# A change to a kernel

A Trainium2 kernel in raw Bass. Each change is traced through the code before it is run; then its result is given, and at the end why.

## The inputs

From the reference program:

~~~python
kernel_name = 'mk_sandwich_d1_jaxref_r2_48c96b'
~~~

The reference program's inputs, by name, type and shape:

~~~text
L0_attn_r: float32 [8, 2048, 512]
L0_attn_B_re: float32 [64]
L0_attn_B_im: float32 [64]
L0_attn_C_re: float32 [512, 64]
L0_attn_C_im: float32 [512, 64]
L0_attn_P_re: float32 [64]
L0_attn_P_im: float32 [64]
L0_attn_Q_re: float32 [64]
L0_attn_Q_im: float32 [64]
L0_attn_diag_re: float32 [64]
L0_attn_diag_im: float32 [64]
L0_attn_step: float32 [1]
L0_attn_D: float32 [1]
L0_ffn_wf: float32 [512, 512]
L0_ffn_uf: float32 [512, 512]
L0_ffn_bf: float32 [512]
L0_ffn_wi: float32 [512, 512]
L0_ffn_ui: float32 [512, 512]
L0_ffn_bi: float32 [512]
L0_ffn_wc: float32 [512, 512]
L0_ffn_uc: float32 [512, 512]
L0_ffn_bc: float32 [512]
L0_ffn_wo: float32 [512, 512]
L0_ffn_uo: float32 [512, 512]
L0_ffn_bo: float32 [512]
L0_ffn_in_c: float32 [512]
~~~

## The kernel

This version passes the check below. Parts that the changes do not touch are left out, as marked.

~~~python
import numpy as np
import concourse.bass as bass
from concourse import mybir
from contextlib import ExitStack
F32 = mybir.dt.float32
F16 = mybir.dt.float16
I32 = mybir.dt.int32
ALU = mybir.AluOpType
ACT = mybir.ActivationFunctionType
AX = mybir.AxisListType
MUL, ADD, SUB, MAX = ALU.mult, ALU.add, ALU.subtract, ALU.max
L, B, H, N = 2048, 8, 512, 64
NK = 16
G = 32
NG = H // G
# ... lines 16 to 30 left out
SM_END = SM_MH + 1
PARTS = [(0, 0), (0, 1), (1, 0)]
TERMS = [(kt, lw, lx) for kt in range(4) for lw, lx in PARTS]
class Engine:
# ... lines 35 to 37 left out
    def wait_ge(self, sem, value):
        if value > self.met.get(sem.name, 0):
            self.e.wait_ge(sem, value)
            self.met[sem.name] = value
class Chain:
    def __init__(self, engine, sems, name):
        self.engine, self.sems, self.name = engine, sems, name
        self.last, self.count = None, {}
    def __call__(self, name=None):
        if self.last:
            self.engine.wait_ge(self.sems[self.last], self.count[self.last])
        self.last = name or self.name
        self.count[self.last] = self.count.get(self.last, 0) + 1
        return self.engine.e
# ... lines 52 to 70 stand in the diff
    return NP * g + max(i for i, p in enumerate(PIECES) if p[0] == k) + 1
def weight_steps(i):
    at = {j: [] for j in range(-1, 16)}
    def steps(n, places):
# ... lines 75 to 78 left out
        else:
            names = [("load", 0)] + [("cut", f) for f in range(4)] + [("cut2", f) for f in range(4)]
        for j, (name, f) in zip(places, names):
            at[j].append((name, n, f))
# ... lines 83 to 97 left out
def prep_schedule():
    at, todo = {}, []
    for i in range(64):
        if i % 2 == 0 and i // 2 + 1 < NU:
            q = i // 2 + 1
            todo = [[] for _ in range(8)]
            for r, first in enumerate((0, 1, 3, 4)):
                for d, stage in enumerate(("stat", "add", "norm", "part")):
                    todo[first + d].insert(0, (stage, 4 * q + r))
        for m in range(4):
            at[i, m] = []
            for _ in range(2 if i == 1 else 1 if i or m >= 2 else 0):
# ... lines 110 to 115 left out
def s4_lstm_program(nc, x, xr, xg, wts, cst, small, four, out):
    ctx = ExitStack()
    with ctx:
        big = ctx.enter_context(nc.sbuf_tensor("big", [128, WORDS], F32))
        bank = [ctx.enter_context(nc.psum_tensor(f"bank{i}", [128, 512], F32)) for i in range(8)]
# ... lines 121 to 131 stand in the diff
        for i in range(R1):
            s[f"xl{i}"] = ctx.enter_context(nc.semaphore(f"s_xl{i}"))
        top = [0]
        def take(n):
            a = top[0]
            top[0] += n
            assert top[0] <= WORDS, top[0]
            return big[:, a:a + n]
# ... lines 140 to 143 left out
        sm = take(SM_END)
        invS = take(4)
        inc16 = take(4).bitcast(F16).rearrange("p (l m) -> p l m", l=2)
        ident = sm[:, SM_ID:SM_ID + 128]
        one = sm[:, SM_ONE:SM_ONE + 128]
        mhalf = sm[:, SM_MH:SM_MH + 1]
        top[0] += -top[0] % 8
# ... lines 151 to 162 stand in the diff
            return take(4096).bitcast(F16).rearrange("p (l h t) -> p l h t", l=2, h=G)
        def turns16():
            return take(2048).rearrange("p (h t) -> p h t", h=16)
# ... lines 166 to 180 stand in the diff
        Y = [take(4096).rearrange("p (k b h) -> p k b h", k=16, b=8) for _ in range(2)]
        win_at = top[0]
        win = take(2048)
        wout = take(2048).bitcast(F16).rearrange("p (l n) -> p l n", l=2)
        mx = take(12)
        scl = take(16).rearrange("p (r n) -> p r n", r=2)
        top[0] = conv0
        Fo = take(16 * 2 * 128).rearrange("p (k f s) -> p k f s", k=16, f=2)
        xt = [take(4096).rearrange("p (b h) -> p b h", b=8) for _ in range(3)]
        st6 = take(8 * 6 * 2).rearrange("p (i b s) -> p i b s", i=2, b=8)
        q1, q2, q3 = (take(1024).rearrange("p (k n) -> p k n", k=16) for _ in range(3))
        EL = take(2048).rearrange("p (k n) -> p k n", k=16)
        KL = take(2048).rearrange("p (k n) -> p k n", k=16)
# ... lines 194 to 200 stand in the diff
        CF = take(4)
        hc = take(6)
        Er2 = take(256).rearrange("p (a n) -> p a n", a=2)
        EE = [take(256).rearrange("p (a n) -> p a n", a=2) for _ in range(2)]
        LT = take(512).rearrange("p (a n) -> p a n", a=4)
        OE = take(512).rearrange("p (a f s) -> p a f s", a=2, f=2)
        V = take(128)
        Cst = take(512)
        Gs = take(128)
        dg = take(8)
        sums = take(32).rearrange("p (i r c) -> p i r c", i=2, r=4)
        waste = take(512)
        PB = sm[:, SM_PB:SM_PB + 520].rearrange("p (r n) -> p r n", r=8)
# ... lines 214 to 217 left out
        cosl = sm[:, SM_COS:SM_COS + 16]
        sinl = sm[:, SM_SIN:SM_SIN + 16]
        dmod = sm[:, SM_DM:SM_DM + 64]
# ... lines 221 to 237 left out
        W = [big[:, a:a + 2048].bitcast(F16).rearrange("p (l k o) -> p l k o", l=2, k=4) for a in w_at]
# ... lines 239 to 252 left out
        xs16 = [find(512).bitcast(F16).rearrange("p (l h) -> p l h", l=2) for _ in range(NX)]
        stt_ = [find(8) for _ in range(4)]
        x2T += [find(1024).bitcast(F16).rearrange("p (l k t) -> p l k t", l=2, k=4) for _ in range(R - 3)]
        x1 += [find(1024).rearrange("p (c h) -> p c h", c=2) for _ in range(R1 - 2)]
        cf = find(1024).rearrange("p (m t) -> p m t", m=4)
        cb = [find(1024).bitcast(F16).rearrange("p (l m t) -> p l m t", l=2, m=4) for _ in range(2)]
        cu = find(1024).rearrange("p (c o) -> p c o", c=2)
        hp = [find(512) for _ in range(3)]
        ho = [find(512) for _ in range(2)]
        sth = [find(8) for _ in range(3)]
        bias0 = find(12).rearrange("p (g m) -> p g m", g=3)
        inv = [invS[:, g:g + 1] for g in range(4)]
        bias = sm[:, SM_BIAS:SM_BIAS + 12].rearrange("p (g m) -> p g m", g=3)
        in_c = sm[:, SM_INC:SM_INC + 4]
        bo = sm[:, SM_BO:SM_BO + 512]
# ... lines 268 to 271 left out
        def sync_program(e):
            w = Engine(e)
            def load_x(k):
                if k >= 3:
                    w.wait_ge(s["rows"], k - 2)
                    w.wait_ge(s["sqs"], k - 2)
                e.dma_start(xt[k % 3], xv[k]).then_inc(s[f"xt{k % 3}"], 16)
            def load_u(n):
# ... lines 280 to 288 stand in the diff
                if n >= 3:
                    w.wait_ge(s["cv"], 16 * (n - 3) + 16)
                src = bass.AP(kpad, (g * G + 16 * f) * 256, [[1, 128], [256, 16], [1, 128]])
                e.dma_start(T[n % 3], src).then_inc(s[f"T{n % 3}"], 16)
            def store_y(g):
                w.wait_ge(s["gl"], 8 * g + 8)
                e.dma_start(yd[g], Y[g % 2]).then_inc(s[f"y{g % 2}"], 16)
            def load_W(n, sem, value):
                w.wait_ge(s[sem], value)
                w.wait_ge(s["wd"], 16 * (n + 1))
                e.dma_start(W[n], wd[n]).then_inc(s[f"W{n}"], 16)
            e.dma_start(sm, small).then_inc(s["sm"], 16)
            load_x(0)
            e.dma_start(Cst, cst).then_inc(s["cst"], 16)
            load_x(1)
            e.dma_start(Fo, four).then_inc(s["four"], 16)
            load_x(2)
            for n in range(3):
                load_u(n)
            for k in range(16):
                if k + 3 < 16:
                    load_x(k + 3)
                if k == 11:
                    w.wait_ge(s["kparts"], 1)
                    e.dma_start(kpad.ap().rearrange("(m p) s -> p m s", p=128), Kw.rearrange("p (m s) -> p m s", m=4)).then_inc(s["kp"], 16)
                if k in (6, 9, 13, 15):
                    load_u((6, 9, 13, 15).index(k) + 3)
# ... lines 316 to 322 stand in the diff
            w.wait_ge(s["mv"], 16)
            for i in range(1, NG + 1):
                tasks = weight_steps(i)
                def weights(j):
                    for step, n, f in tasks[j]:
# ... lines 328 to 331 left out
                                w.wait_ge(s[sem], value)
                            e.dma_start(win, wts[m]).then_inc(s["w"], 16)
                        if step == "cut2" and f == 3:
# ... lines 335 to 340 stand in the diff
                if i < NG:
                    load_T(i, 0)
# ... lines 343 to 355 stand in the diff
                        load_T(i, 1)
                    weights(j)
            def load_x1(i):
# ... lines 359 to 361 left out
                w.wait_ge(s["cv"], G * (NG - 1))
                src = x[i % 8, 256 * j:256 * j + 256, :].rearrange("(c s) h -> s c h", c=2)
                e.dma_start(x1[i % R1], src).then_inc(s[f"xl{i % R1}"], 16)
            def load_y(q, c):
                j, b0, k = q // 4, 2 * (q % 4), 2 * q + c
                src = yd[:, :, 2 * j + c, b0:b0 + 2, :].rearrange("g t b h -> t g b h")
                if q == 0:
                    w.wait_ge(s["y0"], 16 * 7)
                    w.wait_ge(s["y1"], 16 * 7)
                    w.wait_ge(s["cv"], G * (NG - 1))
# ... lines 372 to 394 left out
            w.wait_ge(s["cv"], G * NG)
            w.wait_ge(s["y0"], 16 * 8)
            w.wait_ge(s["y1"], 16 * 8)
# ... lines 398 to 431 left out
            w.wait_ge(s["wd"], 16 * 8)
            w.wait_ge(s["kp"], 16)
        def pool_program(e):
            w = Engine(e)
            c = Chain(w, s, "pl")
            def cmul(orr, oi, ar, ai, br_, bi_, w1, w2, name=None):
                c().tensor_tensor(w1, ar, br_, MUL).then_inc(s["pl"], 1)
                c().tensor_tensor(w2, ai, bi_, MUL).then_inc(s["pl"], 1)
                c().tensor_tensor(orr, w1, w2, SUB).then_inc(s["pl"], 1)
# ... lines 441 to 447 left out
            w.wait_ge(s["sm"], 16)
            c().tensor_scalar(tau, sm[:, SM_STEP:SM_STEP + 1], 1e-6, None, MAX).then_inc(s["pl"], 1)
# ... lines 450 to 496 left out
            w.wait_ge(s["cst"], 16)
# ... lines 498 to 500 left out
            for o_, (wr, wi) in enumerate(((QBr, QBi), (QPr, QPi))):
# ... lines 502 to 505 left out
            for o_, (wr, wi) in enumerate(((Br, Bi), (Pr, Pi))):
# ... lines 507 to 513 left out
                for f, (p_, q_) in enumerate(((ha, hb), (hn, ha))):
                    scaled(LT[:, 2 * o_ + f, 0:64], dmod, p_)
                    scaled(LT[:, 2 * o_ + f, 64:128], dmod, q_, "fac" if o_ and f else None)
            def power(k):
                w.wait_ge(s["as_"], k + 1)
                c().tensor_copy(Ak[:, k, 0, :], As[:, k, :]).then_inc(s["pl"], 1)
# ... lines 520 to 529 stand in the diff
                e.tensor_tensor(ug, ug, st(1), MUL).then_inc(s["nrm"], 1)
            for k in range(16):
                w.wait_ge(s["aggr"], k + 1)
# ... lines 533 to 540 left out
                if k == 8:
                    w.wait_ge(s["KL"], 1)
                    c("kw").memset(Kw, 0.0).then_inc(s["kw"], 1)
                if k % 4 == 3 and k < 15:
                    norm(k // 4)
                if k in (12, 14):
# ... lines 547 to 558 stand in the diff
                    w.wait_ge(s["ag1"], n + 1)
                    e.tensor_scalar(st[:, 7:8], st[:, 7:8], EPS, None, ADD).then_inc(s["r1e"], 1)
                    w.wait_ge(s["r1e"], n + 1)
                    e.tensor_tensor(st[:, 7:8], st[:, 7:8], mhalf, ALU.pow).then_inc(s["r1"], 1)
                if stage == "add":
                    w.wait_ge(s["ag2"], n + 1)
                    e.tensor_scalar(st[:, 7:8], st[:, 7:8], EPS, None, ADD).then_inc(s["r2e"], 1)
                    w.wait_ge(s["r2e"], n + 1)
                    e.tensor_tensor(st[:, 7:8], st[:, 7:8], mhalf, ALU.pow).then_inc(s["r2"], 1)
            def head(j, n):
                for step, t in head_steps(n):
                    if step == "stat":
                        o = 16 * j + t
                        st = sth[o % 3]
                        w.wait_ge(s["hag"], o + 1)
                        e.tensor_scalar(st[:, 7:8], st[:, 7:8], EPS, None, ADD).then_inc(s["rhe"], 1)
                        w.wait_ge(s["rhe"], o + 1)
                        e.tensor_tensor(st[:, 7:8], st[:, 7:8], mhalf, ALU.pow).then_inc(s["rh"], 1)
# ... lines 577 to 592 left out
        def act_program(e):
# ... lines 594 to 599 left out
            for q in range(4):
                bk = bank[6 + q % 2]
                w.wait_ge(s["E"], q + 1)
                e.activation(ET[:, 4 * q:4 * q + 4, :], bk[:, :].rearrange("p (k n) -> p k n", k=4), ACT.Copy).then_inc(s["ET"], 1)
            def total(k, b, NB):
                w.wait_ge(s[f"xt{k % 3}"], 16 * (k // 3 + 1))
                c().activation(waste, xt[k % 3][:, b, :], ACT.Copy, accum_out=sums[:, k % 2, 0, b - NB:b - NB + 1]).then_inc(s["ac"], 1)
            def mean(k, NB):
                i = k % 2
                c().activation(sums[:, i, 1, 0:8 - NB], sums[:, i, 0, 0:8 - NB], ACT.Copy, scale=-1.0 / H).then_inc(s["ac"], 1)
                c().activation(mvk[:, k, NB:8, 0], sums[:, i, 0, 0:8 - NB], ACT.Copy, scale=1.0 / H).then_inc(s["ac"], 1)
# ... lines 611 to 615 left out
            def state(n):
                g, k = divmod(n, 15)
                Xg = X[g % 2].rearrange("p k l h b -> p k l (h b)")
                if k:
                    w.wait_ge(s["st"], 14 * g + k)
                else:
                    w.wait_ge(s["stin"], g + 1)
                if g >= 2:
                    w.wait_ge(s["cv"], G * (g - 1))
                e.activation(Xg[:, k, 0], bS[n % 2][:, 0:256], ACT.Copy, scale=BACK).then_inc(s["sthi"], 1)
            def outm(g, i):
# ... lines 627 to 629 left out
                lo = 0 if k < 0 else wide
                o = bM[n % 2][:, 0:(h1 - h0) * wide].rearrange("p (h t) -> p h t", t=wide)
                w.wait_ge(s["om"], n + 1)
# ... lines 633 to 647 stand in the diff
                    j = 3 * (k - 12)
                    state(j)
                    outm(0, j)
# ... lines 651 to 665 left out
                c("var").activation(mvk[:, k, NB:8, 1], sums[:, k % 2, 2, 0:8 - NB], ACT.Copy, scale=1.0 / H).then_inc(s["var"], 1)
                if k == 4:
                    w.wait_ge(s["inv0"], 1)
                    e.activation(OE[:, 0].rearrange("p f s -> p (f s)"), bank[6][:, 0:256], ACT.Copy).then_inc(s["OE0"], 1)
                if k == 8:
                    w.wait_ge(s["inv1"], 1)
                    e.activation(OE[:, 1].rearrange("p f s -> p (f s)"), bank[7][:, 0:256], ACT.Copy).then_inc(s["OE1"], 1)
                    w.wait_ge(s["V"], 1)
                    e.activation(V, bank[0][:, 0:128], ACT.Copy).then_inc(s["V2"], 1)
                    w.wait_ge(s["Gp"], 1)
                    e.activation(Gs, bank[1][:, 0:128], ACT.Copy).then_inc(s["Gs"], 1)
                if k == 15:
# ... lines 678 to 696 stand in the diff
            w.wait_ge(s["C16"], 1)
            w.wait_ge(s["Gm"], 1)
            w.wait_ge(s["kp"], 16)
            def conv(g, h):
                if h % 4 == 3:
                    n = 8 * g + h // 4
                    w.wait_ge(s["cv"], G * g + h + 1)
# ... lines 704 to 707 left out
                    e.activation(oy, bC[n % NC][:, :].rearrange("p (h c) -> p c h", h=4), ACT.Gelu, scale=scale[:, 8:9]).then_inc(s["gl"], 1)
            for i in range(1, NG + 1):
                tasks = weight_steps(i)
                for j in range(16):
                    if i < NG and j < 15:
                        state(15 * i + j)
                    if i < NG and j < NP:
# ... lines 715 to 723 stand in the diff
                            part = slice(512 * f, 512 * f + 512)
                            w.wait_ge(s["w"], 16 * (n + 1))
                            w.wait_ge(s["w_scl"], g + 1)
                            if m:
                                w.wait_ge(s["wd"], 16 * m)
                            e.activation(wout[:, 0, part], win[:, part], ACT.Copy, scale=scl[:, 1, g:g + 1]).then_inc(s["w_hi"], 1)
            w.wait_ge(s["cv"], G * (NG - 1))
            def part(n):
# ... lines 732 to 735 left out
                e.activation(xs16[n % NX][:, 0, :], x2[n % 2], ACT.Copy).then_inc(s["xhi"], 1)
# ... lines 737 to 740 left out
            w.wait_ge(s["cv"], G * NG)
            w.wait_ge(s["y0"], 16 * 8)
            w.wait_ge(s["y1"], 16 * 8)
# ... lines 744 to 769 left out
        def dve_program(e):
# ... lines 771 to 774 left out
            c().tensor_scalar(nLr, row(Lr), -1.0, None, MUL).then_inc(s["dv"], 1)
            c().tensor_scalar(s2, sinl, it2, None, MUL).then_inc(s["dv"], 1)
            c("dr").tensor_tensor(dr, bc(cosl, 64), bm(nLr, 16), MUL).then_inc(s["dr"], 1)
            c().tensor_tensor(q2, bc(cosl, 64), bm(row(Li), 16), MUL).then_inc(s["dv"], 1)
            c("di").tensor_tensor(di, bc(s2, 64), q2, SUB).then_inc(s["di"], 1)
# ... lines 780 to 783 left out
            c().tensor_tensor(q1, q1, q3, ADD).then_inc(s["dv"], 1)
            c().reciprocal(q1, q1).then_inc(s["dv"], 1)
            c().tensor_tensor(dr, dr, q1, MUL).then_inc(s["dv"], 1)
# ... lines 787 to 793 left out
                c().tensor_tensor(As[:, k, :], E, ident, ADD).then_inc(s["dv"], 1)
# ... lines 795 to 811 left out
            def kappa2():
# ... lines 813 to 817 left out
                    c(name).tensor_tensor(k_, src[:, r, :], cosl, MUL).then_inc(s[name or "dv"], 1)
                c().tensor_scalar(k11r, k11r, 1.0, None, ADD).then_inc(s["dv"], 1)
                c().tensor_tensor(n1, k11r, k11r, MUL).then_inc(s["dv"], 1)
                c().tensor_tensor(n2, k11i, k11i, MUL).then_inc(s["dv"], 1)
                c().tensor_tensor(n1, n1, n2, ADD).then_inc(s["dv"], 1)
                c().reciprocal(n1, n1).then_inc(s["dv"], 1)
                c().tensor_tensor(n2, k10r, k11r, MUL).then_inc(s["dv"], 1)
                c().tensor_tensor(n3, k10i, k11i, MUL).then_inc(s["dv"], 1)
                c().tensor_tensor(n2, n2, n3, ADD).then_inc(s["dv"], 1)
                c().tensor_tensor(kr, n2, n1, MUL).then_inc(s["dv"], 1)
                c().tensor_tensor(n2, k10i, k11r, MUL).then_inc(s["dv"], 1)
                c().tensor_tensor(n3, k10r, k11i, MUL).then_inc(s["dv"], 1)
                c().tensor_tensor(n2, n2, n3, SUB).then_inc(s["dv"], 1)
                c().tensor_tensor(ki, n2, n1, MUL).then_inc(s["dv"], 1)
            def kappa_E():
                kr, ki = kap[:, 11, :], kap[:, 12, :]
                c().tensor_tensor(q1, bc(kr, 64), dr, MUL).then_inc(s["dv"], 1)
                c().tensor_tensor(q2, bc(ki, 64), di, MUL).then_inc(s["dv"], 1)
                w.wait_ge(s["ksum"], 1)
                w.wait_ge(s["inv0"], 1)
                c().tensor_tensor(KL[:, :, 0:64], q1, q2, ADD).then_inc(s["dv"], 1)
                c().tensor_tensor(q1, bc(kr, 64), di, MUL).then_inc(s["dv"], 1)
                c().tensor_tensor(q2, bc(ki, 64), dr, MUL).then_inc(s["dv"], 1)
                c("KL").tensor_tensor(KL[:, :, 64:128], q1, q2, SUB).then_inc(s["KL"], 1)
            def kernel_out():
# ... lines 843 to 845 left out
                c().tensor_copy(Ks, bank[6][:, :].rearrange("p (m s) -> p m s", m=4)).then_inc(s["dv"], 1)
                c().tensor_scalar(Ks[:, :, 0:1], Ks[:, :, 0:1], sm[:, SM_D:SM_D + 1], None, ADD).then_inc(s["dv"], 1)
                c().tensor_reduce(dg[:, 0:1], V, AX.X, MAX, apply_absolute_value=True).then_inc(s["dv"], 1)
                c().tensor_reduce(dg[:, 1:2], Cst, AX.X, MAX, apply_absolute_value=True).then_inc(s["dv"], 1)
                c("kmax").tensor_reduce(dg[:, 2:3], Ks.rearrange("p m s -> p (m s)"), AX.X, MAX, apply_absolute_value=True).then_inc(s["kmax"], 1)
# ... lines 851 to 853 left out
                c().tensor_reduce(m3, bank[7][0:3, 0:128], AX.X, MAX).then_inc(s["dv"], 1)
                c().tensor_scalar(m3, m3, 1e-18, None, MAX).then_inc(s["dv"], 1)
                c().tensor_scalar(m3.bitcast(I32), m3.bitcast(I32), 0x7F800000, None, ALU.bitwise_and).then_inc(s["dv"], 1)
                c("kmx").tensor_scalar(dg[0:3, 4:7], ident[0:3, 0:3], m3, None, MUL).then_inc(s["kmx"], 1)
            def kernel_parts():
                v, rv, rk, y, m = (scale[:, i:i + 1] for i in (0, 3, 5, 6, 7))
                w.wait_ge(s["kdg"], 2)
                c().tensor_copy(scale[:, 0:3], bank[7][:, 128:131]).then_inc(s["dv"], 1)
                c().reciprocal(scale[:, 3:6], scale[:, 0:3]).then_inc(s["dv"], 1)
                c().tensor_scalar(m, scale[:, 4:5], rv, 16.0, MUL, MUL).then_inc(s["dv"], 1)
                c().tensor_scalar(rk, rk, 4096.0, None, MUL).then_inc(s["dv"], 1)
                c().tensor_tensor(y, rk, m, ALU.min).then_inc(s["dv"], 1)
                c("gs").reciprocal(scale[:, 8:9], y).then_inc(s["gs"], 1)
                c().tensor_scalar(m, y, v, 32.0, MUL, MUL).then_inc(s["dv"], 1)
                c().tensor_scalar(Cst, Cst, m, None, MUL).then_inc(s["dv"], 1)
# ... lines 869 to 881 stand in the diff
                Xg = X[g % 2].rearrange("p k l h b -> p k l (h b)")
                e.scalar_tensor_tensor(Xg[:, k, 1], bS[n % 2][:, 0:256], BACK, Xg[:, k, 0], MUL, SUB).then_inc(s["stlo"], 1)
            def outm(g, i):
                k, h0, h1 = PIECES[i]
                n = NP * g + i
                wide = 1 if k < 0 else 2 ** k
                lo = 0 if k < 0 else wide
                o = bM[n % 2][:, 0:(h1 - h0) * wide].rearrange("p (h t) -> p h t", t=wide)
# ... lines 890 to 900 stand in the diff
                for b in range(NB):
                    w.wait_ge(s[f"xt{k % 3}"], 16 * (k // 3 + 1))
                    if k >= 2:
                        w.wait_ge(s["aggr"], k - 1)
                    ins = e.bn_stats(st6[:, i, b, :], xt[k % 3][:, b, :])
                    if b == NB - 1:
                        ins.then_inc(s["rows"], 1)
# ... lines 908 to 910 left out
                w.wait_ge(s["rows"], k + 1)
                for b in range(NB):
                    ins = e.bn_aggr(mvk[:, k, b, :], st6[:, i, b, :])
                    if b == NB - 1:
                        ins.then_inc(s["aggr"], 1)
# ... lines 916 to 927 left out
                    kernel_parts()
                if k == 15:
                    for j in (9, 10):
# ... lines 931 to 953 stand in the diff
            w.wait_ge(s["kp"], 16)
            wm = Chain(w, s, "w_m")
            for i in range(1, NG + 1):
                tasks = weight_steps(i)
                for j in range(16):
                    if i < NG and j < 15:
# ... lines 960 to 968 stand in the diff
                        part = slice(512 * f, 512 * f + 512)
                        if step == "most":
# ... lines 971 to 986 left out
                        if step == "cut2":
                            w.wait_ge(s["w_hi"], 4 * m + f + 1)
                            w.wait_ge(s["w_scl"], g + 1)
                            e.scalar_tensor_tensor(wout[:, 1, part], win[:, part], scl[:, 1, g:g + 1], wout[:, 0, part], MUL, SUB).then_inc(s["w_lo"], 1)
# ... lines 991 to 994 left out
            w.wait_ge(s["cv"], G * (NG - 1))
            b0().tensor_copy(inc16[:, 0, :], in_c).then_inc(s["b0"], 1)
            b0().tensor_tensor(inc16[:, 1, :], in_c, inc16[:, 0, :], SUB).then_inc(s["b0"], 1)
            w.wait_ge(s["gl"], 8 * NG)
# ... lines 999 to 1002 left out
            def prep(stage, n):
                q, cc, bi = unit_of(n)
                i, k, st, x2k = 2 * q + bi, 2 * q + cc, stt_[n % 4], x2[n % 2]
                xs = x1[i % R1][:, cc, :]
                if stage == "stat":
# ... lines 1008 to 1010 left out
                    pr().bn_stats(st[:, 0:6], yt[k % 2][:, :, bi, :]).then_inc(s["pr"], 1)
                    pr("ag1").bn_aggr(st[:, 6:8], st[:, 0:6]).then_inc(s["ag1"], 1)
                if stage == "add":
# ... lines 1014 to 1017 left out
                    pr("yu").tensor_scalar(x2k.rearrange("p (g h) -> p g h", g=NG), yt[k % 2][:, :, bi, :],
                                           st[:, 6:7], st[:, 7:8], SUB, MUL).then_inc(s["yu"], 1)
                    w.wait_ge(s[f"xl{i % R1}"], 16 * (i // R1 + 1))
                    pr().tensor_tensor(xs, xs, x2k, ADD).then_inc(s["pr"], 1)
                    pr().bn_stats(st[:, 0:6], xs).then_inc(s["pr"], 1)
                    pr("ag2").bn_aggr(st[:, 6:8], st[:, 0:6]).then_inc(s["ag2"], 1)
                if stage == "norm":
                    w.wait_ge(s["r2"], n + 1)
                    pr("x2").tensor_scalar(x2k, xs, st[:, 6:7], st[:, 7:8], SUB, MUL).then_inc(s["x2"], 1)
                if stage == "part":
# ... lines 1028 to 1031 left out
                    e.tensor_tensor(xs16[n % NX][:, 1, :], x2k, xs16[n % NX][:, 0, :], SUB).then_inc(s["xlo"], 1)
# ... lines 1033 to 1042 left out
            w.wait_ge(s["cv"], G * NG)
            w.wait_ge(s["y0"], 16 * 8)
            w.wait_ge(s["y1"], 16 * 8)
            def gates(i, m):
# ... lines 1047 to 1055 left out
                hi, lo = (cb[i % 2][:, l, m, :] for l in range(2))
                if i >= 8:
                    w.wait_ge(s["ls"], 2 * (i // 8))
                ch().tensor_copy(hi, cf[:, m, :]).then_inc(s["c"], 1)
                ch().tensor_tensor(lo, cf[:, m, :], hi, SUB).then_inc(s["c"], 1)
# ... lines 1061 to 1067 left out
            def head(j, at):
                for step, t in head_steps(at):
                    o = 16 * j + t
                    i, cc = divmod(o, 2)
                    st = sth[o % 3]
# ... lines 1073 to 1079 left out
                    if step == "stat":
                        w.wait_ge(s["th"], o + 1)
                        hv().bn_stats(st[:, 0:6], hp[o % 3]).then_inc(s["hst"], 1)
                        hv("hag").bn_aggr(st[:, 6:8], st[:, 0:6]).then_inc(s["hag"], 1)
                    if step == "out":
# ... lines 1085 to 1087 left out
                        hv("hn").tensor_scalar(ho[o % 2], hp[o % 3], st[:, 6:7], st[:, 7:8], SUB, MUL).then_inc(s["hn"], 1)
# ... lines 1089 to 1101 left out
        def pe_program(e):
            w = Engine(e)
            for q in range(4):
                bk = bank[6 + q % 2]
                w.wait_ge(s["sq"], 1)
                w.wait_ge(s["sm"], 16)
                if q >= 2:
                    w.wait_ge(s["ET"], q - 1)
                for i in range(4):
                    ins = e.transpose(bk[:, i * 128:(i + 1) * 128], EL[:, 4 * q + i, :], ident)
                    if i == 3:
                        ins.then_inc(s["E"], 1)
            def inverse(o_, src):
                bk = bank[6 + o_]
                w.wait_ge(s["ET"], 4)
                w.wait_ge(s["four"], 16)
                for k in range(16):
                    ins = e.matmul(bk[:, 0:256], src[:, k, :], Fo[:, k].rearrange("p f s -> p (f s)"), start=(k == 0), stop=(k == 15))
                    if k == 15:
                        ins.then_inc(s[f"inv{o_}"], 1)
# ... lines 1122 to 1126 left out
            def kappa():
                w.wait_ge(s["ET"], 4)
                w.wait_ge(s["CF"], 1)
                for k in range(16):
                    ins = e.matmul(bank[7][:, 4 * k:4 * k + 4], ET[:, k, :], CF, start=True, stop=True)
                    if k == 15:
                        ins.then_inc(s["ksum"], 1)
            def vectors():
# ... lines 1135 to 1137 left out
                for a, (o_, f) in enumerate(FOUR):
                    ins = e.matmul(bank[0][:, 0:128], LT[:, 2 * o_ + f, :], OE[:, o_, f, :], start=(a == 0), stop=(a == 3))
                    if a == 3:
                        ins.then_inc(s["V"], 1)
                for a, (o_, f) in enumerate(FOUR):
                    ins = e.matmul(bank[1][:, 0:128], OE[:, o_, f, :], LT[:, 2 * o_ + f, :], start=(a == 0), stop=(a == 3))
                    if a == 3:
                        ins.then_inc(s["Gp"], 1)
                w.wait_ge(s["V2"], 1)
                w.wait_ge(s["neg"], 1)
                for m in range(4):
# ... lines 1149 to 1158 stand in the diff
                if n == 0:
# ... lines 1160 to 1169 stand in the diff
                Xg = X[g % 2].rearrange("p k l h b -> p k l (h b)")
                if k:
                    w.wait_ge(s["stlo"], n)
                    w.wait_ge(s["ak"], 8)
                    for a, (lw, lx) in enumerate(PARTS):
                        ins = e.matmul(o, Ak[:, 7, lw, :], Xg[:, k - 1, lx], start=False, stop=(a == 2))
                        if a == 2:
                            ins.then_inc(s["st"], 1)
            def outm(g, i):
# ... lines 1179 to 1183 left out
                if n >= 2:
                    w.wait_ge(s["omlo"], n - 1)
                w.wait_ge(s["C16"], 1)
                w.wait_ge(s["ak"], max(k, 0) + 1)
                if k >= 0:
                    w.wait_ge(s["omlo"], piece_done(g, k - 1))
                for a, (lw, lx) in enumerate(PARTS):
                    r = C16[:, lx, g * G:(g + 1) * G].unsqueeze(2) if k < 0 else Mg[:, lx, h0:h1, 0:wide]
                    ins = e.matmul(o, Ak[:, max(k, 0), lw, :], r, start=(a == 0), stop=(a == 2))
                    if a == 2:
                        ins.then_inc(s["om"], 1)
            def conv(g, h):
                q, n = h % 4, 8 * g + h // 4
# ... lines 1197 to 1211 stand in the diff
                        ins.then_inc(s["cv"], 1)
            for k in range(16):
# ... lines 1214 to 1276 left out
            def xpart(i, m):
# ... lines 1278 to 1283 left out
                for g in range(3):
                    w.wait_ge(s[f"W{2 * g}"], 16)
                    for n, (kt, lw, lx) in enumerate(TERMS):
                        last = i % 8 == 0 and n == 11
                        ins = e.matmul(gate_out(m, g), W[2 * g][:, lw, kt, m * 128:(m + 1) * 128], src[:, lx, kt, :],
                                       start=(n == 0 and g != 1), stop=last, skip_group_check=True)
                        if last:
                            ins.then_inc(s["gm"], 1)
            def cpart(i, m):
                src = cb[(i - 1) % 2]
                for g in range(3):
                    w.wait_ge(s[f"W{2 * g + 1}"], 16)
                    for n, (kt, lw, lx) in enumerate(TERMS):
                        w.wait_ge(s["c"], 5 * (4 * (i - 1) + kt) + 5)
                        ins = e.matmul(gate_out(m, g), W[2 * g + 1][:, lw, kt, m * 128:(m + 1) * 128], src[:, lx, kt, :],
# ... lines 1299 to 1301 left out
            def last_state(j):
# ... lines 1303 to 1305 left out
                for cc in range(2):
# ... lines 1307 to 1309 left out
                    for a, (kt, lw, lx) in enumerate(TERMS):
                        w.wait_ge(s["c"], 5 * (4 * (8 * j + 7) + kt) + 5)
                        ins = e.matmul(bH[n % 2][:, :], src[:, lx, kt, cc * 128:(cc + 1) * 128], W[7][:, lw, kt, :], start=(a == 0), stop=(a == 11))
                        if a == 11:
                            ins.then_inc(s["ls"], 1)
            def head(j, at):
                for step, t in head_steps(at):
                    if step == "mm":
# ... lines 1318 to 1321 left out
                        for a, (kt, lw, lx) in enumerate(TERMS):
                            ins = e.matmul(bH[n % 2][:, :], x2T[i % R][:, lx, kt, cc * 128:(cc + 1) * 128], W[6][:, lw, kt, :], start=(a == 0), stop=(a == 11))
# ... lines 1324 to 1327 left out
            for g in range(3):
                w.wait_ge(s[f"W{2 * g + 1}"], 16)
                for m in range(4):
                    for n, (kt, lw, lx) in enumerate(TERMS):
                        ins = e.matmul(bank[6][:, g * 4 + m:g * 4 + m + 1], W[2 * g + 1][:, lw, kt, m * 128:(m + 1) * 128],
# ... lines 1333 to 1357 left out
def kernel(**inputs):
# ... lines 1359 to 1364 left out
    xg = np.ascontiguousarray(xr.reshape(B, NK, 128, NG, G).transpose(3, 2, 1, 4, 0)).reshape(NG, 128, NK * G * B)
    wts = np.ascontiguousarray(np.stack([a[f"L0_ffn_{n}"].T.reshape(4, 128, 512).transpose(1, 0, 2).reshape(128, 2048) for n in _WN]))
    cst = np.ascontiguousarray(np.concatenate([a["L0_attn_C_re"].T, a["L0_attn_C_im"].T], 0))
# ... lines 1368 to 1391 left out
    four = np.stack([fc, fs], 1).astype(np.float32)
    four = np.ascontiguousarray(four.reshape(16, 128, 2, 128).transpose(1, 0, 2, 3))
    nc = _bacc.Bacc("TRN2", target_bir_lowering=False, num_devices=1)
    arrays, args = {}, []
    for name, arr in (("x", x), ("xr", xr), ("xg", xg), ("wts", wts), ("cst", cst), ("small", small), ("four", four)):
        arrays[name] = arr
        args.append(nc.dram_tensor(name, arr.shape, _mybir.dt.from_np(arr.dtype), kind="ExternalInput").ap())
# ... lines 1399 to 1402 left out
~~~

## The check

Each version is built for the chip and then run in the instruction-level simulator with its race detector on. The run must end, and the outputs must be finite and agree with the reference within bounds. A version can fail by a data race, a semaphore race, a deadlock, NaN or inf, wrong values, a read of memory that it has not written, or a refusal by the build. The simulator fills memory that was never written with NaN and refuses most reads of bytes that still belong to an earlier tile.

## Change 1, to the kernel above

~~~diff
--- before.py
+++ after.py
@@ -52,19 +52,8 @@
 TODO = {2: "inverse0", 3: "square0", 4: "square1", 5: "square2", 6: "square3", 7: "square4", 8: "square5", 9: "square6", 10: "square7", 11: "parts"}
 PIECES = [(-1, 0, G)] + [(k, 0, G) for k in range(5)] + [(5, 0, 16), (5, 16, 32)] + [(6, 8 * i, 8 * i + 8) for i in range(4)]
 NP = len(PIECES)
-ORDER = ((0, 0), (1, 0), (0, 1), (1, 1))
 CONVS = [3] * 5 + [1] * 7 + [3, 3, 2, 2]
 CONV_AT = [range(sum(CONVS[:j]), sum(CONVS[:j + 1])) for j in range(16)]
-CUTS_AT = {}
-for _i in range(2, NG):
-    for _q in range(4):
-        for _r in range(4):
-            CUTS_AT.setdefault((_i, 4 * _q + _r), []).append((4 * _i + 4 + _q, *ORDER[_r]))
-for _q, _j in enumerate((2, 4, 8, 10, 12, 14)):
-    for _d, _l, _f in ((0, 0, 0), (0, 0, 1), (1, 1, 0), (1, 1, 1)):
-        CUTS_AT.setdefault((1, _j + _d), []).append((6 + _q, _l, _f))
-def cut_place(n):
-    return {4: 3, 3: 4}.get(n, n)
 def norm_place(n):
     return n if n < 3 else n - 1
 def piece_done(g, k):
@@ -121,11 +110,11 @@
         kpad = nc.dram_tensor("kpad", (H, 256), F32, kind="Internal")
         yd = nc.dram_tensor("yd", (NG, 128, NK, B, G), F32, kind="Internal").ap()
         wd = nc.dram_tensor("wd", (8, 128, 2, 4, 512), F16, kind="Internal").ap()
-        names = ("sm cst four kp xt0 xt1 xt2 u0 u1 u2 T0 T1 T2 y0 y1 w wd W0 W1 W2 W3 W4 W5 W6 W7 "
+        names = ("sm cst four kp xt0 xt1 xt2 u00 u01 u02 u03 u10 u11 u12 u13 u20 u21 u22 u23 T0 T1 T2 y0 y1 w wd W0 W1 W2 W3 W4 W5 W6 W7 "
                  "pl dv ac pe it2 den1 den2 dr di dr2 di2 E sig1 sig2 sig3 sig4 E0 neg ET CF fac e0t e0 sq sqo as_ ak kw "
                  "inv0 inv1 OE0 OE1 ksum KL V V2 Gs Gp kv kd kmax kdg kmx Gm C16 gs kparts "
                  "rows aggr tot sqs var eps mv "
-                 "sub nrm nrm3a nrm3 uhi ulo stin st sthi stlo om omhi omlo cv gl "
+                 "sub nrm nrm3a nrm3 stin st sthi stlo om omhi omlo cv gl "
                  "w_max w_m w_t w_scl w_hi w_lo "
                  "yl0 yl1 o0 o1 b0 pr ag1 ag2 r1e r1 r2e r2 yu x2 xt_0 xt_1 xhi xlo fb gm ga c ls hm hd th hst hag rhe rh hn hres").split()
         s = {n: ctx.enter_context(nc.semaphore(f"s_{n}")) for n in names}
@@ -151,12 +140,12 @@
         keep = top[0]
         C16 = take(512).bitcast(F16).rearrange("p (l h) -> p l h", l=2)
         Ak = take(8 * 128).bitcast(F16).rearrange("p (k l n) -> p k l n", k=8, l=2)
-        Gm = take(128).bitcast(F16).rearrange("p (l n) -> p l n", l=2)
+        Gm = take(128)
         mv = take(256).rearrange("p (t s) -> p t s", s=2)
         scale = take(16)
         M, T, u, X = [None] * 2, [None] * 3, [None] * 3, [None] * 2
-        def rows16():
-            return take(4096).bitcast(F16).rearrange("p (k l h b) -> p k l h b", k=16, l=2, h=G)
+        def rows():
+            return take(4096).rearrange("p (k h b) -> p k h b", k=16, h=G)
         def states():
             return take(15 * 256).bitcast(F16).rearrange("p (k l h b) -> p k l h b", k=15, l=2, h=G)
         def cols():
@@ -166,15 +155,15 @@
         m0_at = top[0]
         M[0] = cols()
         t0_at = top[0]
-        T[0], u[0] = turns16(), rows16()
+        T[0], u[0] = turns16(), rows()
         x0_at = top[0]
         X[0] = states()
         u1_at = top[0]
-        u[1] = rows16()
+        u[1] = rows()
         stg_at = top[0]
-        stg = [take(1024).rearrange("p (k h b) -> p k h b", k=4, h=G) for _ in range(3)]
+        take(3072)
         conv0 = top[0]
-        T[1], T[2], u[2] = turns16(), turns16(), rows16()
+        T[1], T[2], u[2] = turns16(), turns16(), rows()
         x1_at = top[0]
         X[1], M[1] = states(), cols()
         y0_at = top[0]
@@ -194,7 +183,7 @@
         ET = KL
         As = q3.rearrange("p k n -> p (k n)").rearrange("p (k n) -> p k n", k=8)
         Kw = q1.rearrange("p k n -> p (k n)")
-        Kh = Kw.bitcast(F16).rearrange("p (m s l) -> p m s l", m=4, l=2)
+        Kf = Kw.rearrange("p (m s) -> p m s", m=4)
         Ks = q2.rearrange("p k n -> p (k n)")[:, 0:512].rearrange("p (m s) -> p m s", m=4)
         rowt = take(24 * 65).rearrange("p (r n) -> p r n", r=24)
         kap = take(16 * 16).rearrange("p (r n) -> p r n", r=16)
@@ -280,9 +269,9 @@
                 g, q = divmod(n, 4)
                 if g >= NG:
                     return
-                if n >= 3:
-                    w.wait_ge(s["ulo"], 2 * cut_place(n - 3) + 2)
-                e.dma_start(stg[n % 3], xg[g][:, 1024 * q:1024 * q + 1024].rearrange("s (k h b) -> s k h b", k=4, h=G)).then_inc(s[f"u{n % 3}"], 16)
+                if g >= 3:
+                    w.wait_ge(s["cv"], G * (g - 2))
+                e.dma_start(u[g % 3][:, 4 * q:4 * q + 4], xg[g][:, 1024 * q:1024 * q + 1024].rearrange("s (k h b) -> s k h b", k=4, h=G)).then_inc(s[f"u{g % 3}{q}"], 16)
             def load_T(g, f):
                 n = 2 * g + f
                 w.wait_ge(s["kp"], 16)
@@ -316,7 +305,6 @@
                 if k == 14:
                     load_u(7)
             load_T(0, 0)
-            load_u(8)
             w.wait_ge(s["rows"], 16)
             w.wait_ge(s["sqs"], 16)
             w.wait_ge(s["ak"], 8)
@@ -335,6 +323,8 @@
                             w.wait_ge(s["w_hi"], 4 * (m + 1))
                             w.wait_ge(s["w_lo"], 4 * (m + 1))
                             e.dma_start(wd[m].rearrange("p l k o -> p l (k o)"), wout).then_inc(s["wd"], 16)
+                for q in range(4):
+                    load_u(4 * (i + 1) + q)
                 weights(-1)
                 if i == 1:
                     load_T(0, 1)
@@ -343,13 +333,10 @@
                 if i == NG - 1:
                     load_W(0, "cv", G * (NG - 2))
                     load_W(2, "cv", G * (NG - 2))
-                    load_W(1, "ulo", 2 * 4 * NG)
+                    load_W(1, "cv", G * (NG - 2))
                 if i == NG:
                     load_W(3, "w_lo", 32)
                 for j in range(16):
-                    for n, l, f in CUTS_AT.get((i, j), ()):
-                        if l and f:
-                            load_u(n + 3)
                     if j == 5 and 2 <= i < NG:
                         store_y(i - 2)
                     if j == 9 and i < NG:
@@ -520,10 +507,10 @@
                 both(Ak[:, k, 1, :], As[:, k, :], Ak[:, k, 0, :], SUB, "ak")
             def norm(n):
                 g, q = divmod(n, 4)
-                ug = stg[n % 3]
+                ug = u[g % 3][:, 4 * q:4 * q + 4]
                 st = lambda r: mvk[:, 4 * q:4 * q + 4, :, r].unsqueeze(2).to_broadcast([128, 4, G, 8])
                 p = norm_place(n)
-                w.wait_ge(s[f"u{n % 3}"], 16 * (n // 3 + 1))
+                w.wait_ge(s[f"u{g % 3}{q}"], 16 * (g // 3 + 1))
                 w.wait_ge(s["mv"], 4 * q + 4)
                 e.tensor_tensor(ug, ug, st(0), SUB).then_inc(s["sub"], 1)
                 w.wait_ge(s["sub"], p + 1)
@@ -547,12 +534,8 @@
                     norm(4 + k // 2 - 6)
             norm(6)
             norm(7)
-            norm(8)
-            for i in range(1, NG):
-                for j in range(16):
-                    for n, l, f in CUTS_AT.get((i, j), ()):
-                        if l and f and n + 3 < 4 * NG:
-                            norm(n + 3)
+            for n in range(8, 4 * NG):
+                norm(n)
             def prep(stage, n):
                 st = stt_[n % 4]
                 if stage == "stat":
@@ -633,15 +616,6 @@
                 if g >= 2:
                     w.wait_ge(s["cv"], G * (g - 1))
                 e.activation(M[g % 2][:, 0, h0:h1, lo:lo + wide], o, ACT.Copy, scale=BACK).then_inc(s["omhi"], 1)
-            def cut(n, f):
-                g, q = divmod(n, 4)
-                if n == 3:
-                    w.wait_ge(s["nrm3"], 1)
-                else:
-                    w.wait_ge(s["nrm"], norm_place(n) + 1)
-                if g >= 3:
-                    w.wait_ge(s["cv"], G * (g - 2))
-                e.activation(u[g % 3][:, 4 * q + 2 * f:4 * q + 2 * f + 2, 0], stg[n % 3][:, 2 * f:2 * f + 2], ACT.Copy).then_inc(s["uhi"], 1)
             for k in range(16):
                 NB = 6 if 12 <= k < 15 else 5
                 if NB == 6:
@@ -678,19 +652,10 @@
                     for j in (9, 10):
                         state(j)
                         outm(0, j)
-                if k in (6, 9, 13, 15):
-                    q = (6, 9, 13, 15).index(k)
-                    cut(q, 0)
-                    cut(q, 1)
-                if k == 14:
-                    cut(4, 0)
-                    cut(4, 1)
             for j in range(11, 15):
                 state(j)
                 if j == 11:
                     outm(0, j)
-            cut(5, 0)
-            cut(5, 1)
             w.wait_ge(s["rows"], 16)
             w.wait_ge(s["mv"], 16)
             w.wait_ge(s["ak"], 8)
@@ -715,9 +680,6 @@
                         outm(i, j)
                     for h in CONV_AT[j]:
                         conv(i - 1, h)
-                    for n, l, f in CUTS_AT.get((i, j), ()):
-                        if l == 0 and n < 4 * NG:
-                            cut(n, f)
                     for step, n, f in tasks[j]:
                         if step == "cut":
                             m, g = 2 * (n // 4) + n % 2, n // 4
@@ -869,13 +831,9 @@
                 c().tensor_copy(C16[:, 0, :], Cst).then_inc(s["dv"], 1)
                 c("C16").tensor_tensor(C16[:, 1, :], Cst, C16[:, 0, :], SUB).then_inc(s["C16"], 1)
                 w.wait_ge(s["Gs"], 1)
-                c().tensor_scalar(Gs, Gs, rv, 2.0, MUL, MUL).then_inc(s["dv"], 1)
-                c().tensor_copy(Gm[:, 0, :], Gs).then_inc(s["dv"], 1)
-                c("Gm").tensor_tensor(Gm[:, 1, :], Gs, Gm[:, 0, :], SUB).then_inc(s["Gm"], 1)
-                c().tensor_scalar(Ks, Ks, y, None, MUL).then_inc(s["dv"], 1)
+                c("Gm").tensor_scalar(Gm, Gs, rv, 2.0, MUL, MUL).then_inc(s["Gm"], 1)
                 w.wait_ge(s["kw"], 1)
-                c().tensor_copy(Kh[:, :, 127:255, 0], Ks).then_inc(s["dv"], 1)
-                c("kparts").tensor_tensor(Kh[:, :, 127:255, 1], Ks, Kh[:, :, 127:255, 0], SUB).then_inc(s["kparts"], 1)
+                c("kparts").tensor_scalar(Kf[:, :, 127:255], Ks, y, None, MUL).then_inc(s["kparts"], 1)
             def state(n):
                 g, k = divmod(n, 15)
                 w.wait_ge(s["sthi"], n + 1)
@@ -890,11 +848,6 @@
                 w.wait_ge(s["omhi"], n + 1)
                 Mg = M[g % 2]
                 e.scalar_tensor_tensor(Mg[:, 1, h0:h1, lo:lo + wide], o, BACK, Mg[:, 0, h0:h1, lo:lo + wide], MUL, SUB).then_inc(s["omlo"], 1)
-            def cut(n, f):
-                g, q = divmod(n, 4)
-                hi, lo = (u[g % 3][:, 4 * q + 2 * f:4 * q + 2 * f + 2, l] for l in range(2))
-                w.wait_ge(s["uhi"], 2 * cut_place(n) + f + 1)
-                e.tensor_tensor(lo, stg[n % 3][:, 2 * f:2 * f + 2], hi, SUB).then_inc(s["ulo"], 1)
             for k in range(16):
                 NB = 6 if 12 <= k < 15 else 5
                 i = k % 2
@@ -931,23 +884,15 @@
                         state(j)
                         outm(0, j)
                     st = lambda r: mvk[:, 12:16, :, r].unsqueeze(2).to_broadcast([128, 4, G, 8])
-                    w.wait_ge(s["u0"], 32)
+                    w.wait_ge(s["u03"], 16)
                     w.wait_ge(s["mv"], 16)
-                    c("nrm3a").tensor_tensor(stg[0], stg[0], st(0), SUB).then_inc(s["nrm3a"], 1)
-                    c("nrm3").tensor_tensor(stg[0], stg[0], st(1), MUL).then_inc(s["nrm3"], 1)
-                if k in (6, 9, 13, 15):
-                    q = (6, 9, 13, 15).index(k)
-                    cut(q, 0)
-                    cut(q, 1)
-                if k == 14:
-                    cut(4, 0)
-                    cut(4, 1)
+                    u3 = u[0][:, 12:16]
+                    c("nrm3a").tensor_tensor(u3, u3, st(0), SUB).then_inc(s["nrm3a"], 1)
+                    c("nrm3").tensor_tensor(u3, u3, st(1), MUL).then_inc(s["nrm3"], 1)
             for j in range(11, 15):
                 state(j)
                 if j == 11:
                     outm(0, j)
-            cut(5, 0)
-            cut(5, 1)
             w.wait_ge(s["sqs"], 16)
             w.wait_ge(s["ak"], 8)
             w.wait_ge(s["mv"], 16)
@@ -960,9 +905,6 @@
                         state(15 * i + j)
                     if i < NG and j < NP:
                         outm(i, j)
-                    for n, l, f in CUTS_AT.get((i, j), ()):
-                        if l == 1 and n < 4 * NG:
-                            cut(n, f)
                     for step, n, f in tasks[j]:
                         g = n // 4
                         m = 2 * g + n % 2
@@ -1149,10 +1091,15 @@
                     ins = e.matmul(bank[6][:, m * 128:(m + 1) * 128], Cst[:, m * 128:(m + 1) * 128], V, start=True, stop=True)
                     if m == 3:
                         ins.then_inc(s["kv"], 1)
+            def wait_u(n):
+                if n == 3:
+                    w.wait_ge(s["nrm3"], 1)
+                else:
+                    w.wait_ge(s["nrm"], norm_place(n) + 1)
             def state_in(n):
                 g, k = divmod(n, 15)
                 o = bS[n % 2][:, 0:256]
-                w.wait_ge(s["ulo"], 2 * cut_place(4 * g + k // 4) + 2)
+                wait_u(4 * g + k // 4)
                 w.wait_ge(s["Gm"], 1)
                 if n >= 2:
                     w.wait_ge(s["stlo"], n - 1)
@@ -1160,10 +1107,9 @@
                     w.wait_ge(s["V2"], 1)
                 if n == 1:
                     w.wait_ge(s["Gs"], 1)
-                for a, (lw, lx) in enumerate(PARTS):
-                    ins = e.matmul(o, Gm[:, lw, :], u[g % 3][:, k, lx].rearrange("p h b -> p (h b)"), start=(a == 0), stop=(k == 0 and a == 2))
-                    if a == 2 and k == 0:
-                        ins.then_inc(s["stin"], 1)
+                ins = e.matmul(o, Gm, u[g % 3][:, k].rearrange("p h b -> p (h b)"), start=True, stop=(k == 0))
+                if k == 0:
+                    ins.then_inc(s["stin"], 1)
             def state(n):
                 g, k = divmod(n, 15)
                 o = bS[n % 2][:, 0:256]
@@ -1197,15 +1143,14 @@
                 bk = bC[n % NC]
                 o = bk[:, q * 128:(q + 1) * 128].rearrange("p (k b) -> p k b", b=8)
                 t = 2 * g + h // 16
-                Th = T[t % 3].rearrange("p h t -> p (h t)").bitcast(F16).rearrange("p (h t l) -> p h t l", h=16, l=2)
                 w.wait_ge(s[f"T{t % 3}"], 16 * (t // 3 + 1))
-                w.wait_ge(s["ulo"], 2 * cut_place(4 * g + 3) + 2)
+                for q in range(4):
+                    wait_u(4 * g + q)
                 w.wait_ge(s["stlo"], 15 * g + 15)
                 w.wait_ge(s["omlo"], NP * g + NP)
                 if q == 0 and n >= NC:
                     w.wait_ge(s["gl"], n - NC + 1)
-                for a, (lw, lx) in enumerate(PARTS):
-                    e.matmul(o, Th[:, h % 16, :, lw], u[g % 3][:, :, lx, h, :], start=(a == 0), stop=False)
+                e.matmul(o, T[t % 3][:, h % 16, :], u[g % 3][:, :, h, :], start=True, stop=False)
                 for a, (lw, lx) in enumerate(PARTS):
                     ins = e.matmul(o[:, 1:16], M[g % 2][:, lw, h, :], X[g % 2][:, :, lx, h, :], start=False, stop=(a == 2))
                     if a == 2:
~~~

### Trace

1. Hunks in order.
- Module level: `ORDER`, `CUTS_AT` and `cut_place` go.
- Semaphores: `u0..u2` become twelve `u{slot}{quarter}`; `uhi` and `ulo` go.
- Layout: `Gm` becomes 128 fp32 words. `u[*]` becomes fp32 `[128,16,G,8]`, 4096 words as before. `stg` becomes an unnamed `take(3072)`.
- `Kh` (fp16 pairs) becomes `Kf` (fp32 words).
- sync: `load_u` writes `u[g % 3]` directly behind `cv`. `load_u(8)` leaves the prologue, and each `i` starts with four `load_u`. `load_W(1)` waits on `cv`.
- pool: `norm` works in place on `u`, and n=8..63 run in one loop.
- act: `cut` goes.
- dve: `cut` goes; `Gm` and `Kf` are written once in fp32; quarter 3 of `u[0]` is normalised in place.
- PE: `wait_u` is new; `state_in` and the first `conv` product become single fp32 matmuls; `conv` gains a `for q in range(4)` loop.

2. Layout. `rows()` takes 16·32·8 = 4096 words, the same as 16·2·32·8 halves in 4096 words. The first part of `scale` still follows `mv`. `Gm` keeps 128 words. No address after it moves, and no total grows. Semaphores rise by 12−3−2 = 7.

3. Do the new direct loads overwrite live prep data? `u[0]` and `u[1]` lie below `conv0`, while prep tensors start at `conv0`. `u[2]` sits at conv0+4096..8192 (after `T[1]`, `T[2]`), which is exactly `xt[0]`, since `Fo` takes 16·2·128 = 4096. The load for g=2 now happens at i=1, after sync has passed `w.wait_ge(s["rows"], 16)`, `w.wait_ge(s["sqs"], 16)` and `mv` ≥ 16. Those are the waits that `load_x` itself uses to free an `xt` slot, so that reuse is covered.

4. Slot reuse of `u`. g=3 goes to `u[0]` at i=2, with `cv` ≥ 32·1, meaning all of conv(0,·). g=8 at i=7 waits `cv` ≥ 192, so conv(5) is finished, and 5%3 = 8%3 = 2. g=15 at i=14 waits 416 = 32·13, so conv(12) is finished. At i=15 and 16, g ≥ 16 returns. State products of the old group precede its convs on PE, and MATMULs complete in program order, so `cv` covers their reads too.

5. Can that wait cycle? At i, sync waits for conv(i−2), which PE runs in its iteration i−1. This needs T(i−2,·), whose second half is loaded in sync iteration i−1, and the first in i−2. The weight tasks of i−1 are also issued before. At i=2: conv(0) needs T(0,0) from the prologue and T(0,1) from i=1. u for g=1 was loaded in prep (n=4,5,7,6). No cycle appears in the printed lines.

6. Norm counting. Pool order is 0,1,2,4,5,6,7,8..63, with places 0,1,2,3,4,5,6,7.., as `norm_place` gives. `wait_u(3)` uses `nrm3`; `wait_u(4)` waits `nrm` ≥ 4, the fourth Pool norm. Data semaphore: `u03` reaches 16 after the first load, and DVE waits 16. For g=3, `u0q` is waited to 32; one load per quarter semaphore is in flight because the next one needs `cv`, itself behind the norm. This closes.

7. Does PE see the new writers? `state_in` calls `wait_u(4 * g + k // 4)`: k=0 → quarter 0, k=14 → quarter 3. DVE produces quarter 3 of g=0 in `k == 15`, before states 11..14, the same point where the old `cut(3)` stood. `Gm` is one fp32 write with `Gm` incremented. Both operands are fp32 in SBUF, 128×128 and 256 columns, within one bank.

8. Toeplitz values. `Kf[:, :, 127:255]` receives Ks·y in words that `Kw` was zeroed to by Pool; DVE waits `kw`. Each word formerly held a hi/lo pair and now holds the fp32 value. The load pattern `[[1,128],[256,16],[1,128]]` is unchanged and `T[t % 3][:, h % 16, :]` reads the fp32 word. The scale y is still compensated by `scale[:, 8:9]`.

9. `load_W(1, "cv", 448)` replaces a wait for the last cut. The base of `W[1]` stands in left-out lines, so which old tenant it covers is not visible; `stg` no longer has accesses.

10. `conv` on PE, line by line. `q, n = h % 4, 8 * g + h // 4`; `o` is sliced with that q, so the output columns are right. Then:
`for q in range(4):` / `wait_u(4 * g + q)`.
The Python loop rebinds `q`. After it q is 3 for every h. The next guard is
`if q == 0 and n >= NC:` / `w.wait_ge(s["gl"], n - NC + 1)`.
It is now false for every h, so PE never emits that wait in `conv`. The question is whether another path orders the ACT read of `bC[n % NC]` before PE's `start=True` write.

11. First trips, i=1. ACT performs Gelu on bank n when h%4==3, then continues with `state` and `outm`, whose `sthi`/`omhi` lead through DVE to `stlo`/`omlo`, which PE awaits. For example h=16 runs at j=6, while the Gelu of n=0 was issued at j=1; the later outm chain orders them if NC is 4. Middle trips, such as i=8, have the same indirect ordering.

12. Last trip, i=NG=16, g=15. The guards `if i < NG` on ACT and DVE drop `state` and `outm`. PE's remaining waits in conv are T (loaded during i=15), `nrm` at group 15, `stlo` ≥ 240 and `omlo` ≥ 192, all constant over the group. None follows a Gelu of g=15. n runs 120..127. `bS` and `bM` use two banks each (`n % 2`), so at most four of eight banks remain for `bC`, although the NC definition is left out. With NC=4, n=124 (h=16) writes the bank that the Gelu for n=120 reads; before the change, `gl` ≥ 121 stood there. Now the ACT read waits for `cv` ≥ 484, and nothing holds PE back. A smaller NC makes the reuse earlier.

13. The Trainium skill's PSUM page says a TensorE write and a ScalarE read of the same bank × quadrant at once are a collision, unarbitrated, and that banks must be semaphore-guarded. Here the guard is gone on every schedule; ACT FIFO order does not bind PE.

14. Ranking: the lost `gl` wait is the only fault found. Wrong values could follow if the write overtook the read, but the unordered pair itself exists regardless of timing. The forecast is a data race on a `bC` bank between PE's conv matmul and ACT's Gelu, most surely in the last group.

Verdict before the run: it fails with a data race (chance of passing: 4 in 100).

### Result

The version failed with a data race.

~~~text
PsumBankConflict: PSUM bank conflict (core 0): PE WRITE(bank6) and the earlier Activation READ(bank6) both use PSUM bank 6, partitions 0-31, and nothing orders them: the earlier instruction is Activation instruction #732 and engine PE is only synchronized with Activation instructions through #731.
Prior Instruction I-2829 : ACT Activation wait:S[s_cv]>=480 out=[dt.float32@big_set+40756:[[53204, 128], [32, 128], [1, 4]]] in=[dt.float32@bank6_set:[[512, 128], [1, 128], [128, 4]], 0, dt.float32@big_set+3344:[[53204, 128], [1, 1]], 0] func=ActivationFunctionType.Gelu  update:S[s_gl]++1
Current Instruction I-20332 :  PE Matmult out=[dt.float32@bank6_set:[[512, 128], [1, 128]]] in=[dt.float32@big_set+9560:[[53204, 128], [256, 16], [1, 8]], dt.float32@big_set+8472:[[53204, 128], [1, 128]]] start_tensor_calc=True stop_tensor_calc=False tile_size=(128, 128) tile_position=(0, 0) 
~~~

## Trying a fix

Step 10 found it: the rebound `q` kills the `gl` guard. The Gelu reading bank6 waits `cv` 480, hence n=119; operand addresses 8472 and 9560 give h=8, n=122, so likely NC=3, not step 12's 4. A repair can restore `gl` ≥ 120; renaming the loop variable does.

~~~diff
--- before.py
+++ after.py
@@ -1145,6 +1145,6 @@
                 t = 2 * g + h // 16
                 w.wait_ge(s[f"T{t % 3}"], 16 * (t // 3 + 1))
-                for q in range(4):
-                    wait_u(4 * g + q)
+                for r in range(4):
+                    wait_u(4 * g + r)
                 w.wait_ge(s["stlo"], 15 * g + 15)
                 w.wait_ge(s["omlo"], NP * g + NP)
~~~

With `q` left at `h % 4`, the first product of each bank again waits for the Gelu that read its previous contents, and all four `wait_u` calls remain. The wait is the one the passing kernel had, so it should add no cycle. No semaphore count or address changes. The remaining risk is a second fault in the final phase, such as `load_W(1)` or reuse of freed space, whose lines are partly left out; it weighs little. Chance of passing: 89 in 100.

The patched version passed the check.

The passing run confirms the cure for the simulator; the patched version was not run on a chip. It restores the bank-reuse wait as it stood, adds no further order, and gives up no part of the change. The value NC=3 is inferred from the message's addresses, since its definition is left out; the patch does not depend on it. The hunks, `load_W(1)` on `cv` included, were passed only together.

## Why change 1 failed

The Trainium skill's PSUM page gives the deciding rule: a TensorE write and a ScalarE read of one bank × quadrant must be ordered, because the hardware does not arbitrate. Before the change the `gl` wait did that. The racing Gelu comes at j=15 of i=15, after ACT's last `state` and `outm`, so no `stlo` or `omlo` value covers it. A chip is exposed too, though whether the accesses overlap there is not run.

The trace in hindsight. The forecast was right. Step 10 decided it, and step 12 correctly explained why indirect ordering ends once `state` and `outm` stop. Step 12's pair, n=124 against n=120, rested on "With NC=4", a guess at a left-out definition; the reported pair lies across groups 14 and 15, and the step had allowed that a smaller NC makes the reuse earlier.

Step 5 has one false detail: it says the second half of T(i−2,·) is loaded in sync iteration i−1. The code issues `load_T(i, 1)` under `if j == 9 and i < NG:` in iteration i itself, so both halves of T(i−2,·) are issued in iteration i−2; only T(0,·) differs, with its first half in the prologue and its second at i=1. From group 1 on the second halves come earlier than the step says, so its finding of no cycle stands.

Two smaller details are also false. Step 3 counts `mv` among the waits that `load_x` uses, but `load_x` waits only on `rows` and `sqs`; those two carry its point. Step 12 calls its listed waits constant over the group, but the `T` wait moves to another semaphore at h=16; that wait follows no Gelu of g=15 either, so the finding stands.

The patched version keeps the direct loads, the single fp32 products and `load_W(1, "cv", ...)`, so the passing run also settles, for the simulator, step 9's doubt about loading `W[1]` behind `cv`; the base of `W[1]` itself stays in left-out lines.

To carry over. When a loop is inserted into a Python function that builds a kernel, check whether its variable is already bound and read later there. A wait that depends on it can vanish from the program, and a PSUM bank may then stay ordered only while other traffic continues.
